# Moving the per-tile id staging from GpSimd to VectorE with padded ids, and running the second tile through the same pipelined tile body as the loop

A Trainium2 kernel in raw Bass, reviewed for correctness before it was run.

## The reference

~~~python
import numpy as np
import jax
import jax.numpy as jnp
def _softmax(x, axis=-1):
    return jax.nn.softmax(x, axis=axis)
def _gelu(x):
    return jax.nn.gelu(x, approximate=True)
def _silu(x):
    return jax.nn.silu(x)
def _sigmoid(x):
    return jax.nn.sigmoid(x)
def _layernorm(x, axis=-1, eps=1e-05):
    m = jnp.mean(x, axis=axis, keepdims=True)
    v = jnp.var(x, axis=axis, keepdims=True)
    return (x - m) / jnp.sqrt(v + eps)
def _scatter_add(tgt, idx, src, axis=0):
    return tgt.at[idx].add(src)
def _segment_sum(src, seg, n):
    return jax.ops.segment_sum(src, seg, n)
kernel_name = 'mk_dlrm_tower_d1_rec_r8_bd5c98'
def setup_inputs(seed: int=0):
    np.random.seed(seed)
    _w = jnp.asarray
    def _rec_inputs():
        import jax
        import jax.numpy as jnp
        _tk = jax.random.key(seed)
        dense_ctx = jax.random.normal(jax.random.fold_in(_tk, 190), (2048, 16), jnp.float32)
        ids = jnp.stack([jax.random.randint(jax.random.fold_in(_tk, 200 + f), (2048,), 0, v, jnp.int32) for f, v in enumerate([125000, 1250, 125000, 12500, 1250, 125000, 12500, 12500, 12500, 1000, 12500, 1250, 1000, 12500, 1250, 125000, 1000, 1000, 1250, 1250, 125000, 1250, 1250, 1000, 125000, 1250])], axis=1)
        tbl_0 = 0.05 * jax.random.normal(jax.random.fold_in(_tk, 500 + 0), (125000, 32), jnp.float32)
        tbl_1 = 0.05 * jax.random.normal(jax.random.fold_in(_tk, 500 + 1), (1250, 32), jnp.float32)
        tbl_2 = 0.05 * jax.random.normal(jax.random.fold_in(_tk, 500 + 2), (125000, 32), jnp.float32)
        tbl_3 = 0.05 * jax.random.normal(jax.random.fold_in(_tk, 500 + 3), (12500, 32), jnp.float32)
        tbl_4 = 0.05 * jax.random.normal(jax.random.fold_in(_tk, 500 + 4), (1250, 32), jnp.float32)
        tbl_5 = 0.05 * jax.random.normal(jax.random.fold_in(_tk, 500 + 5), (125000, 32), jnp.float32)
        tbl_6 = 0.05 * jax.random.normal(jax.random.fold_in(_tk, 500 + 6), (12500, 32), jnp.float32)
        tbl_7 = 0.05 * jax.random.normal(jax.random.fold_in(_tk, 500 + 7), (12500, 32), jnp.float32)
        tbl_8 = 0.05 * jax.random.normal(jax.random.fold_in(_tk, 500 + 8), (12500, 32), jnp.float32)
        tbl_9 = 0.05 * jax.random.normal(jax.random.fold_in(_tk, 500 + 9), (1000, 32), jnp.float32)
        tbl_10 = 0.05 * jax.random.normal(jax.random.fold_in(_tk, 500 + 10), (12500, 32), jnp.float32)
        tbl_11 = 0.05 * jax.random.normal(jax.random.fold_in(_tk, 500 + 11), (1250, 32), jnp.float32)
        tbl_12 = 0.05 * jax.random.normal(jax.random.fold_in(_tk, 500 + 12), (1000, 32), jnp.float32)
        tbl_13 = 0.05 * jax.random.normal(jax.random.fold_in(_tk, 500 + 13), (12500, 32), jnp.float32)
        tbl_14 = 0.05 * jax.random.normal(jax.random.fold_in(_tk, 500 + 14), (1250, 32), jnp.float32)
        tbl_15 = 0.05 * jax.random.normal(jax.random.fold_in(_tk, 500 + 15), (125000, 32), jnp.float32)
        tbl_16 = 0.05 * jax.random.normal(jax.random.fold_in(_tk, 500 + 16), (1000, 32), jnp.float32)
        tbl_17 = 0.05 * jax.random.normal(jax.random.fold_in(_tk, 500 + 17), (1000, 32), jnp.float32)
        tbl_18 = 0.05 * jax.random.normal(jax.random.fold_in(_tk, 500 + 18), (1250, 32), jnp.float32)
        tbl_19 = 0.05 * jax.random.normal(jax.random.fold_in(_tk, 500 + 19), (1250, 32), jnp.float32)
        tbl_20 = 0.05 * jax.random.normal(jax.random.fold_in(_tk, 500 + 20), (125000, 32), jnp.float32)
        tbl_21 = 0.05 * jax.random.normal(jax.random.fold_in(_tk, 500 + 21), (1250, 32), jnp.float32)
        tbl_22 = 0.05 * jax.random.normal(jax.random.fold_in(_tk, 500 + 22), (1250, 32), jnp.float32)
        tbl_23 = 0.05 * jax.random.normal(jax.random.fold_in(_tk, 500 + 23), (1000, 32), jnp.float32)
        tbl_24 = 0.05 * jax.random.normal(jax.random.fold_in(_tk, 500 + 24), (125000, 32), jnp.float32)
        tbl_25 = 0.05 * jax.random.normal(jax.random.fold_in(_tk, 500 + 25), (1250, 32), jnp.float32)
        _rk = jax.random.fold_in(_tk, 7)
        W_top1 = 0.0606339 * jax.random.normal(jax.random.fold_in(_tk, 801), (272, 512), jnp.float32)
        W_top2 = 0.0441942 * jax.random.normal(jax.random.fold_in(_tk, 802), (512, 256), jnp.float32)
        W_top3 = 0.0625 * jax.random.normal(jax.random.fold_in(_tk, 803), (256, 1), jnp.float32)
        b_top1 = jnp.zeros((512,), jnp.float32)
        b_top2 = jnp.zeros((256,), jnp.float32)
        return (dense_ctx, ids, tbl_0, tbl_1, tbl_2, tbl_3, tbl_4, tbl_5, tbl_6, tbl_7, tbl_8, tbl_9, tbl_10, tbl_11, tbl_12, tbl_13, tbl_14, tbl_15, tbl_16, tbl_17, tbl_18, tbl_19, tbl_20, tbl_21, tbl_22, tbl_23, tbl_24, tbl_25, W_top1, b_top1, W_top2, b_top2, W_top3)
    dense_ctx, ids, tbl_0, tbl_1, tbl_2, tbl_3, tbl_4, tbl_5, tbl_6, tbl_7, tbl_8, tbl_9, tbl_10, tbl_11, tbl_12, tbl_13, tbl_14, tbl_15, tbl_16, tbl_17, tbl_18, tbl_19, tbl_20, tbl_21, tbl_22, tbl_23, tbl_24, tbl_25, W_top1, b_top1, W_top2, b_top2, W_top3 = _rec_inputs()
    def _L0_rec_setup():
        import jax, jax.numpy as jnp
        import numpy as np
        M_FIELDS = 26
        H1 = 128
        H2 = 128
        BATCH = 256
        EMB_K = 32
        def _cin_layer(x_prev, x0, W, b):
            return jnp.einsum('bik,bjk,hij->bhk', x_prev, x0, W) + b[None, :, None]
        key = jax.random.key(seed)
        k0, k1, k2, k3, k4 = jax.random.split(key, 5)
        inputs = jax.random.normal(k0, (BATCH, M_FIELDS, EMB_K), dtype=jnp.float32)
        W1 = jax.random.normal(k1, (H1, M_FIELDS, M_FIELDS), dtype=jnp.float32) * 0.05
        b1 = jax.random.normal(k2, (H1,), dtype=jnp.float32) * 0.05
        W2 = jax.random.normal(k3, (H2, H1, M_FIELDS), dtype=jnp.float32) * 0.05
        b2 = jax.random.normal(k4, (H2,), dtype=jnp.float32) * 0.05
        return {'inputs': inputs, 'W1': W1, 'b1': b1, 'W2': W2, 'b2': b2}
    _L0_rec_all = _L0_rec_setup()
    _L0_rec_in = {k: v for k, v in _L0_rec_all.items() if k in ('W1', 'b1', 'W2', 'b2')}
    del _L0_rec_all
    return {'dense_ctx': dense_ctx, 'ids': ids, 'tbl_0': tbl_0, 'tbl_1': tbl_1, 'tbl_2': tbl_2, 'tbl_3': tbl_3, 'tbl_4': tbl_4, 'tbl_5': tbl_5, 'tbl_6': tbl_6, 'tbl_7': tbl_7, 'tbl_8': tbl_8, 'tbl_9': tbl_9, 'tbl_10': tbl_10, 'tbl_11': tbl_11, 'tbl_12': tbl_12, 'tbl_13': tbl_13, 'tbl_14': tbl_14, 'tbl_15': tbl_15, 'tbl_16': tbl_16, 'tbl_17': tbl_17, 'tbl_18': tbl_18, 'tbl_19': tbl_19, 'tbl_20': tbl_20, 'tbl_21': tbl_21, 'tbl_22': tbl_22, 'tbl_23': tbl_23, 'tbl_24': tbl_24, 'tbl_25': tbl_25, 'W_top1': W_top1, 'b_top1': b_top1, 'W_top2': W_top2, 'b_top2': b_top2, 'W_top3': W_top3, 'L0_rec_W1': _L0_rec_in['W1'], 'L0_rec_b1': _L0_rec_in['b1'], 'L0_rec_W2': _L0_rec_in['W2'], 'L0_rec_b2': _L0_rec_in['b2']}
def reference(dense_ctx, ids, tbl_0, tbl_1, tbl_2, tbl_3, tbl_4, tbl_5, tbl_6, tbl_7, tbl_8, tbl_9, tbl_10, tbl_11, tbl_12, tbl_13, tbl_14, tbl_15, tbl_16, tbl_17, tbl_18, tbl_19, tbl_20, tbl_21, tbl_22, tbl_23, tbl_24, tbl_25, W_top1, b_top1, W_top2, b_top2, W_top3, L0_rec_W1, L0_rec_b1, L0_rec_W2, L0_rec_b2):
    import jax
    import jax.numpy as jnp
    def _L0_rec_ref(inputs, W1, b1, W2, b2):
        import jax, jax.numpy as jnp
        import numpy as np
        M_FIELDS = 26
        H1 = 128
        H2 = 128
        BATCH = 256
        EMB_K = 32
        def _cin_layer(x_prev, x0, W, b):
            return jnp.einsum('bik,bjk,hij->bhk', x_prev, x0, W) + b[None, :, None]
        x1 = _cin_layer(inputs, inputs, W1, b1)
        x2 = _cin_layer(x1, inputs, W2, b2)
        res = jnp.concatenate([x1, x2], axis=1)
        return jnp.sum(res, axis=-1)
    e = jnp.stack([tbl_0[ids[:, 0]], tbl_1[ids[:, 1]], tbl_2[ids[:, 2]], tbl_3[ids[:, 3]], tbl_4[ids[:, 4]], tbl_5[ids[:, 5]], tbl_6[ids[:, 6]], tbl_7[ids[:, 7]], tbl_8[ids[:, 8]], tbl_9[ids[:, 9]], tbl_10[ids[:, 10]], tbl_11[ids[:, 11]], tbl_12[ids[:, 12]], tbl_13[ids[:, 13]], tbl_14[ids[:, 14]], tbl_15[ids[:, 15]], tbl_16[ids[:, 16]], tbl_17[ids[:, 17]], tbl_18[ids[:, 18]], tbl_19[ids[:, 19]], tbl_20[ids[:, 20]], tbl_21[ids[:, 21]], tbl_22[ids[:, 22]], tbl_23[ids[:, 23]], tbl_24[ids[:, 24]], tbl_25[ids[:, 25]]], axis=1)
    z = _L0_rec_ref(e, L0_rec_W1, L0_rec_b1, L0_rec_W2, L0_rec_b2)
    z = z.reshape(z.shape[0], -1)
    h = jnp.concatenate([z, dense_ctx], axis=1)
    h = jnp.maximum(h @ W_top1 + b_top1, 0.0)
    h = jnp.maximum(h @ W_top2 + b_top2, 0.0)
    y = h @ W_top3
    return y
_drawn_inputs = setup_inputs
def setup_inputs(seed=0):
    import zlib
    import numpy as np
    out = dict(_drawn_inputs(seed))
    spreads = {'b_top1': (0.0, 2.0), 'b_top2': (0.0, 0.8)}
    factors = {'tbl_0': 8.0,
     'tbl_1': 8.0,
     'tbl_2': 8.0,
     'tbl_3': 8.0,
     'tbl_4': 8.0,
     'tbl_5': 8.0,
     'tbl_6': 8.0,
     'tbl_7': 8.0,
     'tbl_8': 8.0,
     'tbl_9': 8.0,
     'tbl_10': 8.0,
     'tbl_11': 8.0,
     'tbl_12': 8.0,
     'tbl_13': 8.0,
     'tbl_14': 8.0,
     'tbl_15': 8.0,
     'tbl_16': 8.0,
     'tbl_17': 8.0,
     'tbl_18': 8.0,
     'tbl_19': 8.0,
     'tbl_20': 8.0,
     'tbl_21': 7.965,
     'tbl_22': 8.0,
     'tbl_23': 8.0,
     'tbl_24': 8.0,
     'tbl_25': 8.0,
     'L0_rec_W1': 7.993,
     'L0_rec_W2': 4.117,
     'dense_ctx': 5.896}
    for name, (base, spread) in spreads.items():
        noise = np.random.default_rng([zlib.crc32(name.encode()), seed]).standard_normal(out[name].shape)
        drawn = base * np.exp(spread * noise) if base else spread * noise
        out[name] = jnp.asarray(drawn.astype(out[name].dtype))
    for name, factor in factors.items():
        out[name] = (out[name] * factor).astype(out[name].dtype)
    return out
~~~

## The kernel before

This version passed the check below.

Parts that the change does not touch are left out, as marked.

~~~python
import concourse.bass as bass
from concourse import mybir
from contextlib import ExitStack
F32 = mybir.dt.float32
ALU = mybir.AluOpType
ACT = mybir.ActivationFunctionType
F16 = mybir.dt.float16
BF16 = mybir.dt.bfloat16
P = 128
TOKENS, FIELDS, EMB, DENSE = 2048, 26, 32, 16
H1, H2, TOP1, TOP2 = 128, 128, 512, 256
TILES = TOKENS // P
TILES_PER_BLOCK = 2
BLOCKS = TILES // TILES_PER_BLOCK
BLOCK = TILES_PER_BLOCK * P
G = P // EMB
STEPS = P // G
HALF = STEPS // 2
HALVES = 2 * TILES_PER_BLOCK
BANK_STEPS = 4
BANKS_PER_HALF = HALF // BANK_STEPS
BANKS_PER_TILE = 2 * BANKS_PER_HALF
BANKS_PER_BLOCK = TILES_PER_BLOCK * BANKS_PER_TILE
SMALL_FIELDS = (17,)
SMALL_ROWS = 1000
NSMALL = len(SMALL_FIELDS)
PER_PART = 8
SMALL_PARTS = SMALL_ROWS // PER_PART
SPLITS = 3
FIRST_SMALL = TILES_PER_BLOCK
SMALL_TILES = TILES - FIRST_SMALL
NA, NB_, NC = 9, 9, 8
A0, B0, C0 = 0, 9, 18
OFF_AB = [2 * sum(NA - x for x in range(d)) for d in range(NA)]
WITHIN_AB = NA * (NA + 1)
OFF_C = [WITHIN_AB + sum(NC - x for x in range(d)) for d in range(NC)]
WITHIN = WITHIN_AB + NC * (NC + 1) // 2
CROSS = NA * NB_
MIXED = NA + NB_
RAW_AB = CROSS + 1
SECOND = RAW_AB + MIXED
COLS = WITHIN + SECOND
ONE = FIELDS
FIELDS1 = FIELDS + 1
SECOND_FROM = 3
SECOND_FIELDS = FIELDS1 - SECOND_FROM
KEPT = NC + 1
ROW_B = NA * FIELDS
WID_B = FIELDS - B0
ROW_C = ROW_B + NB_ * WID_B
PAIRS = ROW_C + NC * NC
W = PAIRS + 1
GRAM_FIELDS = NC - 1
GRAM = GRAM_FIELDS * MIXED
ALL2 = SECOND + MIXED
ONE2, ONE1, SLOT_GRAM = NC, NC + 1, NC + 2
SLOTS = NC + 3
DENSE_PAIRS = [(a, b) for a in range(SPLITS) for b in range(SPLITS) if a + b < 2 * SPLITS - 2]
STACK = len(DENSE_PAIRS)
def build(nc, dense_ctx, ids, tables, w_top1, b_top1, w_top2, b_top2, w_top3, w1, b1, w2, b2, out):
    ctx = ExitStack()
    with ctx:
        def sb(name, shape, dt=F32):
            return ctx.enter_context(nc.sbuf_tensor(name, shape, dt))
        def sem(name):
            return ctx.enter_context(nc.semaphore(name))
        ids_all = sb("ids_all", [P, TILES, FIELDS], mybir.dt.int32)
        ids_now = sb("ids_now", [P, TILES_PER_BLOCK, FIELDS], mybir.dt.int32)
        rows = [sb(f"rows{i}", [P, FIELDS * EMB]) for i in range(2)]
        raw = sb("raw", [P, STEPS, FIELDS])
        sums_flat = sb("sums", [P, FIELDS1 * W])
        sums = sums_flat[:, :].rearrange("p (j c) -> p j c", c=W)
        pairs = [sb(f"pairs{i}", [P, HALF, COLS])[:, :, :] for i in range(2)]
        diag = [sb(f"diag{i}", [P, HALF, FIELDS1, G])[:, :, :, :] for i in range(2)]
        at = 0
        for i in range(2):
            pairs.append(sums_flat[:, at:at + HALF * COLS].rearrange("p (t c) -> p t c", c=COLS))
            at += HALF * COLS
            diag.append(sums_flat[:, at:at + HALF * FIELDS1 * G].rearrange(
# ... lines 80 to 97 left out
        bias_top2 = sb("bias_top2", [P, TOP2 // P])
        dense_rows = sb("dense_rows", [P, TILES, DENSE])
        late = sb("late", [P, max(FIELDS1 * WITHIN, 8 * BLOCK)])
        z = late[:, 0:2 * BLOCK].rearrange("p (m n) -> p m n", n=BLOCK)
# ... lines 102 to 110 left out
        dense_parts = dense_all[:, TOKENS // 2:TOKENS].bitcast(BF16).rearrange(
            "p (t s d) -> p t s d", s=STACK, d=DENSE)
        dense_w = sb("dense_w", [P, TOP1], BF16)
        identity_b = sb("identity_b", [P, P], BF16)
        y_now = sb("y_now", [1, BLOCK])
        found = sb("found", [P, SMALL_TILES, NSMALL * EMB])
        identity16 = sb("identity16", [P, P], F16)
        ids16 = sb("ids16", [P, TILES, NSMALL], F16)
        row_int = sb("row_int", [P, PER_PART], mybir.dt.int32)
        row_of = sb("row_of", [P, PER_PART])
        early = late[0:SMALL_PARTS, :]
        at = 0
        small_rows = early[:, at:at + NSMALL * PER_PART * EMB]
        at += NSMALL * PER_PART * EMB
        small_parts = early[:, at:at + NSMALL * PER_PART * SPLITS * EMB // 2].bitcast(BF16).rearrange(
            "p (f a s k) -> p f a s k", f=NSMALL, a=PER_PART, s=SPLITS)
        at += NSMALL * PER_PART * SPLITS * EMB // 2
        onehot = []
        for i in range(2):
            onehot.append(early[:, at:at + PER_PART * NSMALL * P // 2].bitcast(BF16).rearrange(
                "p (a f n) -> p a f n", f=NSMALL, n=P))
            at += PER_PART * NSMALL * P // 2
        ids_wide = dense_all[0:SMALL_PARTS, 0:SMALL_TILES * NSMALL * P // 2].bitcast(F16).rearrange(
            "p (t n) -> p t n", n=NSMALL * P)
        acc_first = [ctx.enter_context(nc.psum_tensor(f"acc_first{i}", [P, 512], F32)) for i in range(2)]
        acc_second = [ctx.enter_context(nc.psum_tensor(f"acc_second{i}", [P, 512], F32)) for i in range(2)]
        acc_z = [ctx.enter_context(nc.psum_tensor(f"acc_z{i}", [P, 512], F32)) for i in range(2)]
        acc_mlp = [ctx.enter_context(nc.psum_tensor(f"acc_mlp{i}", [P, 512], F32)) for i in range(2)]
        ring = acc_z + acc_mlp
        ids_loaded = sem("ids_loaded")
        ids_copied = sem("ids_copied")
        w1_loaded = sem("w1_loaded")
        w2_loaded = sem("w2_loaded")
        dense_loaded = sem("dense_loaded")
        small_loaded = sem("small_loaded")
        identity_ready = sem("identity_ready")
        identity_ones = sem("identity_ones")
        identity_b_ready = sem("identity_b_ready")
        consts_ready = sem("consts_ready")
        pair_w_ready = sem("pair_w_ready")
        pair_w_raw = sem("pair_w_raw")
        ring_filled = sem("ring_filled")
        ring_emptied = sem("ring_emptied")
        wide_step = sem("wide_step")
        wide_ready = sem("wide_ready")
# ... lines 156 to 158 left out
        top_split = sem("top_split")
        dense_w_loaded = sem("dense_w_loaded")
        gathered = [sem(f"gathered{i}") for i in range(2)]
        tiles_begun = sem("tiles_begun")
        rows_free = sem("rows_free")
        raw_ready = sem("raw_ready")
        half_ready = sem("half_ready")
        triples_done = sem("triples_done")
        triples_copied = sem("triples_copied")
        row_int_ready = sem("row_int_ready")
        small_consts = sem("small_consts")
        small_rows_loaded = sem("small_rows_loaded")
        small_split = sem("small_split")
# ... lines 172 to 188 left out
        SUMS_FROM = W2_FROM + len(w2_jobs)
        WIDE1_FROM = SUMS_FROM + FIELDS
        WIDE2_FROM = WIDE1_FROM + len(wide1_jobs)
        DENSE_FROM = WIDE2_FROM + len(wide2_jobs)
        JOBS = DENSE_FROM + len(dense_jobs)
        MLP_AFTER = {0: 0, 1: 1, 2: 2, 3: 3, 5: 4, BANKS_PER_TILE - 1: 5}
        assert NA == BANKS_PER_TILE + 1
        LOOK_UP_FROM = 3
        RES1, RES2 = TOP1 // P, TOP2 // P
        RESULTS = RES1 + RES2 + 1
        OWN_COPIES = 2 * (NA + NB_ + NC)
        HALF_STEPS = G + 1 + NA + NC + 1
        def pair_column(l0, d):
            return OFF_C[d] if l0 == C0 else OFF_AB[d] + (NB_ - d) * (l0 == B0)
        def pair_run(c0, num, row, wid, n, d):
            return sums[:, c0:c0 + num, row + d:row + d + (wid + 1) * (n - d - 1) + 1:wid + 1]
        def through(i, q, each, more=0):
            return i * (TILES_PER_BLOCK * each) + (q * each + more)
        def columns(q):
            q %= TILES_PER_BLOCK
            return slice(P * q, P * (q + 1))
        def wait_for(eng, semaphore, value):
            if not isinstance(value, int) or value > 0:
                eng.wait_ge(semaphore, value)
        block = ctx.enter_context(nc.Block())
        @block.sync
        def _(sp):
            by_lane = ids.rearrange("(n t g) f -> g t n f", g=G, t=STEPS)
            for g in range(G):
                sp.dma_start(ids_all[EMB * g:EMB * (g + 1), :, :], by_lane[g]).then_inc(ids_loaded, 16)
            for n, f in enumerate(SMALL_FIELDS):
                sp.dma_start(small_rows[:, PER_PART * EMB * n:PER_PART * EMB * (n + 1)],
                             tables[f].rearrange("(p a) k -> p (a k)", a=PER_PART)).then_inc(small_rows_loaded, 16)
            sp.dma_start(w2_rows, w2).then_inc(w2_loaded, 16)
            sp.dma_start(w1_rows[:, :], w1.rearrange("i l m -> i (l m)")).then_inc(w1_loaded, 16)
            sp.dma_start(pair_w[:, PAIRS:W], b1.rearrange("(p o) -> p o", o=1)).then_inc(w1_loaded, 16)
            sp.dma_start(dense_rows[:, :, :], dense_ctx.rearrange("(n p) d -> p n d", p=P)).then_inc(
                dense_loaded, 16)
            for dst, src in (
                (bias[:, 0:1], b1.rearrange("(p o) -> p o", o=1)),
                (bias[:, 1:2], b2.rearrange("(p o) -> p o", o=1)),
                (bias_top1[:, :], b_top1.rearrange("(m p) -> p m", p=P)),
# ... lines 231 to 235 left out
            ):
                sp.dma_start(dst, src, allow_slow_non_contiguous=True).then_inc(small_loaded, 16)
            def store_y(t):
                sp.wait_ge(mlp_copied, (t + 1) * RESULTS)
                sp.dma_start(out.rearrange("n o -> o n")[:, P * t:P * (t + 1)],
                             y_now[:, columns(t)]).then_inc(y_stored, 16)
            for t in range(TILES):
                cols = columns(t)
                sp.wait_ge(triples_copied, 2 * BANKS_PER_TILE * (t + 1))
                for c in range(GRAM_FIELDS):
                    sp.dma_start(gram[MIXED * c:MIXED * (c + 1), cols],
                                 trip2[RAW_AB:RAW_AB + MIXED, c, cols]).then_inc(gram_ready, 16)
                sp.dma_start(trip2[SECOND:ALL2, NC, cols],
                             trip2[RAW_AB:RAW_AB + MIXED, NC - 1, cols]).then_inc(gram_ready, 16)
                if t == 0:
                    sp.wait_ge(top_split, 2 * SPLITS - 1)
                    for n, (_a, b) in enumerate(DENSE_PAIRS):
                        sp.dma_start(dense_w[DENSE * n:DENSE * (n + 1), :], top_parts[:, b, :]).then_inc(dense_w_loaded, 16)
                else:
                    store_y(t - 1)
            store_y(TILES - 1)
            sp.wait_ge(y_stored, 16 * TILES)
        @block.gpsimd
        def _(pool):
            nc.gpsimd.memset(identity[:, :], 1.0).then_inc(identity_ones, 1)
            pool.wait_ge(identity_ones, 1)
            nc.gpsimd.affine_select(out=identity[:, :], in_=identity[:, :], compare_op=ALU.is_equal,
                                    fill=0.0, base=0, pattern=[[-1, P]],
                                    channel_multiplier=1).then_inc(identity_ready, 1)
            nc.gpsimd.iota(row_int[:, :], pattern=[[1, PER_PART]], base=0,
                           channel_multiplier=PER_PART).then_inc(row_int_ready, 1)
            pool.wait_ge(ids_loaded, 16 * G)
            def gather_block(i, fields):
                for q in range(TILES_PER_BLOCK):
                    wait_for(pool, rows_free, i * TILES_PER_BLOCK + (q - 1))
                    nc.gpsimd.tensor_copy(ids_now[:, q, :], ids_all[:, i * TILES_PER_BLOCK + q, :]).then_inc(
                        ids_copied, 1)
                    pool.wait_ge(ids_copied, i * TILES_PER_BLOCK + (q + 1))
                    pool.sem_inc(tiles_begun, 1)
                    for f in fields:
                        nc.gpsimd.indirect_dma_start(
                            out=rows[q % 2][:, EMB * f:EMB * (f + 1)], out_offset=None, in_=tables[f],
                            in_offset=bass.IndirectOffsetOnAxis(ids_now[:, q, f:f + 1], 0),
                        ).then_inc(gathered[q % 2], 16)
            gather_block(0, range(FIELDS))
            with pool.Fori(1, BLOCKS) as i:
                gather_block(i, [f for f in range(FIELDS) if f not in SMALL_FIELDS])
        @block.vector
        def _(dve):
            def set_diag(n):
                for h in (n, n + 1):
                    nc.vector.memset(diag[h].rearrange("p t j g -> p (t j g)").bitcast(BF16), 0.0).then_inc(consts_ready, 1)
                dve.wait_ge(consts_ready, 1 + n * (1 + G) + 2)
                for h in (n, n + 1):
                    for g in range(G):
                        nc.vector.memset(diag[h][EMB * g:EMB * (g + 1), :, ONE, g], 1.0).then_inc(consts_ready, 1)
                dve.wait_ge(consts_ready, 1 + (n + 2) * (1 + G))
            def set_ones(n):
                for h in (n, n + 1):
                    nc.vector.memset(pairs[h][:, :, WITHIN + CROSS:WITHIN + RAW_AB], 1.0).then_inc(ones_ready, 1)
                dve.wait_ge(ones_ready, n + 2)
            dve.wait_ge(row_int_ready, 1)
            nc.vector.tensor_copy(row_of[:, :], row_int[:, :]).then_inc(small_consts, 1)
            dve.wait_ge(identity_ready, 1)
            nc.vector.tensor_copy(identity16[:, :], identity[:, :]).then_inc(small_consts, 1)
            nc.vector.tensor_copy(identity_b[:, :], identity[:, :]).then_inc(identity_b_ready, 1)
            dve.wait_ge(ids_loaded, 16 * G)
            for n, f in enumerate(SMALL_FIELDS):
                nc.vector.tensor_copy(ids16[:, :, n], ids_all[:, :, f]).then_inc(small_consts, 1)
            nc.vector.memset(wide2[:, :, :], 0.0).then_inc(consts_ready, 1)
            set_diag(0)
            dve.wait_ge(w1_loaded, 32)
            lm = w1_rows[:, :].rearrange("p (l m) -> p l m", m=FIELDS)
            ml = w1_rows[:, :].rearrange("p (m l) -> p l m", l=FIELDS)
            for l0, n, wid, at in ((A0, NA, FIELDS, 0), (B0, NB_, WID_B, ROW_B), (C0, NC, NC, ROW_C)):
                m0 = FIELDS - wid
                nc.vector.tensor_tensor(
                    pair_w[:, at:at + n * wid].rearrange("p (l m) -> p l m", m=wid),
                    lm[:, l0:l0 + n, m0:FIELDS], ml[:, l0:l0 + n, m0:FIELDS], ALU.add).then_inc(pair_w_raw, 1)
            dve.wait_ge(pair_w_raw, 3)
            for l0, n, wid, at in ((A0, NA, FIELDS, 0), (B0, NB_, WID_B, ROW_B), (C0, NC, NC, ROW_C)):
# ... lines 317 to 328 left out
            def make_weights():
                dve.wait_ge(ring_emptied, WIDE1_FROM)
                settle()
                def strided(first, stride, n, lo, num, by):
# ... lines 333 to 377 left out
                dve.wait_ge(small_loaded, 16 * 8)
                nc.vector.tensor_scalar(bias[:, :], bias[:, :], float(EMB), None, ALU.mult).then_inc(wide_ready, 1)
            def split_small():
                dve.wait_ge(small_rows_loaded, 16 * NSMALL)
                left = small_rows.rearrange("p (f a k) -> p f a k", f=NSMALL, a=PER_PART)
                for n in range(SPLITS):
                    nc.vector.tensor_copy(small_parts[:, :, :, n, :], left).then_inc(small_split, 1)
                    dve.wait_ge(small_split, 2 * n + 1)
                    if n < SPLITS - 1:
                        nc.vector.tensor_tensor(left, left, small_parts[:, :, :, n, :],
                                                ALU.subtract).then_inc(small_split, 1)
                        dve.wait_ge(small_split, 2 * n + 2)
            def split_dense():
                dve.wait_ge(dense_loaded, 16)
                at = 0
                for a in range(SPLITS):
# ... lines 394 to 402 left out
                    at += num
            def split_top():
                dve.wait_ge(small_loaded, 16 * 8)
                for b in range(SPLITS):
# ... lines 407 to 415 left out
                    nc.vector.tensor_scalar(onehot[n % 2][:, a, :, :].rearrange("p f n -> p (f n)"),
                                            ids_wide[:, n, :], row_of[0:SMALL_PARTS, a:a + 1], None,
                                            ALU.is_equal).then_inc(onehot_ready, 1)
            def add_parts(n):
                dve.wait_ge(small_done, n + 1)
                nc.vector.tensor_reduce(
                    found[:, n, :].rearrange("p (f k) -> p f k", f=NSMALL),
                    acc_first[n % 2][:, 0:NSMALL * SPLITS * EMB].rearrange(
                        "p (f s k) -> p f k s", f=NSMALL, s=SPLITS),
                    mybir.AxisListType.X, ALU.add).then_inc(small_copied, 1)
            def product_tile(i, q, first=False):
                dve.wait_ge(gathered[q], i * (16 * (FIELDS - NSMALL)) + 16 * FIELDS)
                if not first:
                    n = i * TILES_PER_BLOCK + (q - FIRST_SMALL)
                    f = SMALL_FIELDS[0]
                    nc.vector.tensor_copy(rows[q][:, EMB * f:EMB * (f + NSMALL)],
                                          found[:, n, :]).then_inc(found_copied, 1)
                    dve.wait_ge(found_copied, n + 1)
                wait_for(dve, half_ready, i * (HALVES * HALF_STEPS) + 2 * q * HALF_STEPS)
                nc.vector.transpose(raw[:, :, :].rearrange("p t f -> p f t"),
                                    rows[q % 2][:, :].rearrange("p (f t) -> p f t", t=EMB)
                                    ).then_inc(raw_ready, 1)
                dve.wait_ge(raw_ready, i * TILES_PER_BLOCK + (q + 1))
                dve.sem_inc(rows_free, 1)
                for h in range(2):
                    x = raw[:, HALF * h:HALF * (h + 1), :]
                    ab = x[:, :, A0:C0].rearrange("p t (s l) -> p t s l", s=2)
                    half = 2 * q + h
                    dst = pairs[half]
                    wait_for(dve, triples_done, i * BANKS_PER_BLOCK + (BANKS_PER_HALF * (half + 1) - BANKS_PER_BLOCK))
                    for g in range(G):
                        lanes = slice(EMB * g, EMB * (g + 1))
                        nc.vector.tensor_copy(diag[half][lanes, :, 0:FIELDS, g], x[lanes]).then_inc(half_ready, 1)
                    nc.vector.tensor_copy(dst[:, :, WITHIN + RAW_AB:COLS], x[:, :, A0:C0]).then_inc(half_ready, 1)
# ... lines 450 to 462 left out
            split_small()
            dve.wait_ge(ring_emptied, W2_FROM)
            for n in range(SMALL_TILES + 1):
                if n < SMALL_TILES:
                    find_rows(n)
                if n >= 1:
                    add_parts(n - 1)
            dve.wait_ge(ring_filled, SUMS_FROM)
            set_ones(0)
            product_tile(0, 0, first=True)
            make_weights()
            dve.wait_ge(wide_own, OWN_COPIES)
            set_diag(2)
            set_ones(2)
            product_tile(0, 1, first=True)
            split_dense()
            split_top()
            with dve.Fori(1, BLOCKS) as i:
                for q in range(TILES_PER_BLOCK):
                    product_tile(i, q)
        @block.tensor
        def _(pe):
            pe.wait_ge(identity_ready, 1)
            def take_bank(n):
                if n >= len(ring):
                    pe.wait_ge(ring_emptied, n - len(ring) + 1)
                return ring[n % len(ring)]
            def look_up(n):
                pe.wait_ge(onehot_ready, (n + 1) * PER_PART)
                wait_for(pe, small_copied, n - 1)
                for f in range(NSMALL):
                    for a in range(PER_PART):
                        ins = nc.tensor.matmul(
                            acc_first[n % 2][:, SPLITS * EMB * f:SPLITS * EMB * (f + 1)], onehot[n % 2][:, a, f, :],
                            small_parts[:, f, a].rearrange("p s k -> p (s k)"),
                            start=(a == 0), stop=(a == PER_PART - 1))
                ins.then_inc(small_done, 1)
            pe.wait_ge(small_consts, 2 + NSMALL)
            for n, job in enumerate(ids_jobs):
                bank = take_bank(n)
                for x, t in enumerate(job):
                    for f in range(NSMALL):
                        at = P * (NSMALL * x + f)
                        ins = nc.tensor.matmul(
                            bank[0:SMALL_PARTS, at:at + P],
                            ids16[:, FIRST_SMALL + t, f:f + 1].broadcast_to([P, SMALL_PARTS]),
                            identity16[:, :], start=True, stop=True)
                ins.then_inc(ring_filled, 1)
            pe.wait_ge(w2_loaded, 16)
            for n, job in enumerate(w2_jobs):
                bank = take_bank(W2_FROM + n)
                for x, j in enumerate(job):
                    ins = nc.tensor.transpose(bank[:, P * x:P * (x + 1)], w2_rows[:, :, j], identity[:, :])
                ins.then_inc(ring_filled, 1)
            pe.wait_ge(pair_w_ready, 3)
            for j in range(FIELDS):
                bank = take_bank(SUMS_FROM + j)
                pe.wait_ge(ring_emptied, W2_FROM + j // 4 + 1)
                nc.tensor.matmul(bank[:, 0:W], w2_t[:, j, :], pair_w[:, :], start=True, stop=True).then_inc(
                    ring_filled, 1)
                if LOOK_UP_FROM <= j < LOOK_UP_FROM + SMALL_TILES:
                    look_up(j - LOOK_UP_FROM)
            def weights_by_feature():
                pe.wait_ge(wide_ready, 1)
                pe.wait_ge(wide_own, OWN_COPIES)
                for n, job in enumerate(wide1_jobs):
                    bank = take_bank(WIDE1_FROM + n)
# ... lines 530 to 532 left out
                for n, job in enumerate(wide2_jobs):
# ... lines 534 to 536 left out
                    ins.then_inc(ring_filled, 1)
                pe.wait_ge(ring_emptied, DENSE_FROM)
                pe.wait_ge(small_loaded, 16 * 8)
            def dense_by_feature():
                pe.wait_ge(dense_split, 2 * SPLITS - 1)
                pe.wait_ge(identity_b_ready, 1)
                for n, job in enumerate(dense_jobs):
                    if n >= 2:
                        pe.wait_ge(ring_emptied, DENSE_FROM + n - 1)
                    for x, t in enumerate(job):
                        ins = nc.tensor.matmul(acc_mlp[n % 2][:, P * x:P * (x + 1)],
                                               dense_parts[:, t, :, :].rearrange("p s d -> p (s d)"),
                                               identity_b[:, :], start=True, stop=True)
                    ins.then_inc(ring_filled, 1)
            def triple_banks(i, n):
                half, s = divmod(n, BANKS_PER_HALF)
                if s == 0:
                    pe.wait_ge(half_ready, i * (HALVES * HALF_STEPS) + HALF_STEPS * (half + 1))
                wait_for(pe, triples_copied, i * (2 * BANKS_PER_BLOCK) + 2 * (n - 1))
                for x in range(BANK_STEPS):
                    t = BANK_STEPS * s + x
# ... lines 558 to 566 left out
                ins.then_inc(triples_done, 1)
            def layer_sums(i, q):
                cols = columns(q)
                pe.wait_ge(triples_copied, through(i, q + 1, 2 * BANKS_PER_TILE))
                for j in range(FIELDS):
                    nc.tensor.matmul(acc_z[1][:, cols], weights1[0:WITHIN, j, :], trip1[0:WITHIN, j, cols],
# ... lines 573 to 576 left out
                nc.tensor.matmul(acc_z[1][:, cols], weights2[0:SECOND, ONE2, :], trip2[0:SECOND, NC, cols],
                                 start=False, stop=True).then_inc(z_done, 1)
                pe.wait_ge(gram_ready, through(i, q + 1, 16 * NC))
                nc.tensor.matmul(acc_z[0][:, cols], weights1[0:WITHIN, ONE, :], trip1[0:WITHIN, ONE, cols],
                                 start=True, stop=False)
                nc.tensor.matmul(acc_z[0][:, cols], weights2[0:GRAM, SLOT_GRAM, :], gram[0:GRAM, cols],
                                 start=False, stop=False)
                nc.tensor.matmul(acc_z[0][:, cols], weights2[0:ALL2, ONE1, :], trip2[0:ALL2, NC, cols],
                                 start=False, stop=True).then_inc(z_done, 1)
            def mlp_result(i, q, r):
                cols = columns(q)
                def copied(n):
                    return through(i, q, RESULTS, n)
                acc = acc_mlp[r % 2]
                if r < RES1:
                    if r == 0:
                        pe.wait_ge(z_copied, through(i, q, 2, 2))
                    wait_for(pe, mlp_copied, copied(max(r - 1, 0)))
                    chunk = slice(P * r, P * (r + 1))
                    nc.tensor.matmul(acc[:, cols], top1[:, 0, chunk], z[:, 0, cols], start=True, stop=False)
                    nc.tensor.matmul(acc[:, cols], top1[:, 1, chunk], z[:, 1, cols], start=False, stop=False)
                    ins = nc.tensor.matmul(acc[:, cols], dense_w[:, chunk],
                                           dense_t[:, bass.ds(through(i, q, P), P)], start=False, stop=True)
                elif r < RES1 + RES2:
                    pe.wait_ge(mlp_copied, copied(RES1))
                    m = r - RES1
                    for k in range(RES1):
                        ins = nc.tensor.matmul(acc[:, cols], top2[:, k, P * m:P * (m + 1)], hid1[:, k, cols],
                                               start=(k == 0), stop=(k == RES1 - 1))
                else:
                    pe.wait_ge(mlp_copied, copied(RES1 + RES2))
                    for k in range(RES2):
                        ins = nc.tensor.matmul(acc[0:1, cols], top3[:, k:k + 1], hid2[:, k, cols],
                                               start=(k == 0), stop=(k == RES2 - 1))
                ins.then_inc(mlp_done, 1)
            pe.wait_ge(small_copied, SMALL_TILES)
            for n in range(BANKS_PER_TILE):
                triple_banks(0, n)
            weights_by_feature()
            layer_sums(0, 0)
            for n in range(BANKS_PER_TILE, BANKS_PER_BLOCK):
                triple_banks(0, n)
            dense_by_feature()
            pe.wait_ge(ring_emptied, JOBS)
            pe.wait_ge(dense_w_loaded, 16 * STACK)
            for r in range(RESULTS - 1):
                mlp_result(0, 0, r)
            layer_sums(0, 1)
            mlp_result(0, 0, RESULTS - 1)
            with pe.Fori(1, BLOCKS) as i:
                for q in range(TILES_PER_BLOCK):
                    for n in range(BANKS_PER_TILE):
                        triple_banks(i, BANKS_PER_TILE * q + n)
                        if n in MLP_AFTER:
                            mlp_result(i, q - 1, MLP_AFTER[n])
                    layer_sums(i, q)
                    mlp_result(i, q - 1, RESULTS - 1)
            for r in range(RESULTS):
                mlp_result(BLOCKS, -1, r)
        @block.scalar
        def _(act):
            def filled(n):
                act.wait_ge(ring_filled, n + 1)
                return ring[n % len(ring)]
            for n, job in enumerate(ids_jobs):
                bank = filled(n)
                nc.scalar.copy(ids_wide[:, job[0]:job[-1] + 1, :],
                               bank[0:SMALL_PARTS, 0:NSMALL * P * len(job)].rearrange("p (t n) -> p t n", n=NSMALL * P)
                               ).then_inc(ring_emptied, 1)
            for n, job in enumerate(w2_jobs):
                bank = filled(W2_FROM + n)
                nc.scalar.copy(w2_t[:, job[0]:job[-1] + 1, :],
                               bank[:, 0:P * len(job)].rearrange("p (j h) -> p j h", h=P)).then_inc(ring_emptied, 1)
            for j in range(FIELDS):
                bank = filled(SUMS_FROM + j)
                nc.scalar.copy(sums[:, j, :], bank[:, 0:W]).then_inc(ring_emptied, 1)
            def weights_by_feature():
                for n, job in enumerate(wide1_jobs):
                    bank = filled(WIDE1_FROM + n)
                    nc.scalar.copy(weights1[0:WITHIN, job[0]:job[-1] + 1, :],
                                   bank[0:WITHIN, 0:P * len(job)].rearrange("p (j h) -> p j h", h=P)
                                   ).then_inc(ring_emptied, 1)
                for n, job in enumerate(wide2_jobs):
                    bank = filled(WIDE2_FROM + n)
                    nc.scalar.copy(weights2[0:GRAM, job[0]:job[-1] + 1, :],
                                   bank[0:GRAM, 0:P * len(job)].rearrange("p (j h) -> p j h", h=P)
                                   ).then_inc(ring_emptied, 1)
                act.wait_ge(small_loaded, 16 * 8)
            def dense_by_feature():
                for n in range(len(dense_jobs)):
                    act.wait_ge(ring_filled, DENSE_FROM + n + 1)
                    nc.scalar.copy(dense_t[:, 4 * P * n:4 * P * (n + 1)], acc_mlp[n % 2][:, :]).then_inc(ring_emptied, 1)
            def await_sums():
                act.wait_ge(small_done, SMALL_TILES)
                act.wait_ge(ring_emptied, WIDE1_FROM)
                act.wait_ge(wide_step, 1)
            def own_weights(d):
                for l0, n, row, wid in ((A0, NA, 0, FIELDS), (B0, NB_, ROW_B, WID_B), (C0, NC, ROW_C, NC)):
                    if d < n:
                        at = pair_column(l0, d)
                        for c0, num in ((l0, n), (ONE, 1)):
                            nc.scalar.copy(wide1[:, c0:c0 + num, at:at + n - d],
                                           pair_run(c0, num, row, wid, n, d)).then_inc(wide_own, 1)
            def copy_triples(i, n):
                q, first = divmod(n, BANKS_PER_TILE)
                if first == 0:
                    wait_for(act, z_done, through(i, q, 2, -2))
                act.wait_ge(triples_done, i * BANKS_PER_BLOCK + (n + 1))
                tokens = slice(BANK_STEPS * G * n, BANK_STEPS * G * (n + 1))
                nc.scalar.copy(
# ... lines 687 to 693 left out
                ).then_inc(triples_copied, 1)
            def copy_sums(i, q):
                cols = columns(q)
                for n, m in enumerate((1, 0)):
                    act.wait_ge(z_done, through(i, q, 2, n + 1))
                    nc.scalar.activation(z[:, m, cols], acc_z[m][:, cols], ACT.Identity,
                                         bias=bias[:, m:m + 1]).then_inc(z_copied, 1)
            def copy_result(i, q, r):
                cols = columns(q)
                act.wait_ge(mlp_done, through(i, q, RESULTS, r + 1))
                if r < RES1:
                    ins = nc.scalar.activation(hid1[:, r, cols], acc_mlp[r % 2][:, cols], ACT.Relu,
                                               bias=bias_top1[:, r:r + 1])
                elif r < RES1 + RES2:
                    m = r - RES1
                    ins = nc.scalar.activation(hid2[:, m, cols], acc_mlp[r % 2][:, cols], ACT.Relu,
                                               bias=bias_top2[:, m:m + 1])
                else:
                    wait_for(act, y_stored, through(i, q, 16))
                    ins = nc.scalar.copy(y_now[:, cols], acc_mlp[r % 2][0:1, cols])
                ins.then_inc(mlp_copied, 1)
            await_sums()
            own_weights(0)
            for n in range(BANKS_PER_TILE):
                copy_triples(0, n)
                own_weights(n + 1)
            weights_by_feature()
            copy_sums(0, 0)
            for n in range(BANKS_PER_TILE, BANKS_PER_BLOCK):
                copy_triples(0, n)
            dense_by_feature()
            for r in range(RESULTS - 1):
                copy_result(0, 0, r)
            copy_sums(0, 1)
            copy_result(0, 0, RESULTS - 1)
            with act.Fori(1, BLOCKS) as i:
                for q in range(TILES_PER_BLOCK):
                    for n in range(BANKS_PER_TILE):
                        copy_triples(i, BANKS_PER_TILE * q + n)
                        if n in MLP_AFTER:
                            copy_result(i, q - 1, MLP_AFTER[n])
                    copy_sums(i, q)
                    copy_result(i, q - 1, RESULTS - 1)
            for r in range(RESULTS):
                copy_result(BLOCKS, -1, r)
_INS = (["dense_ctx", "ids"] + [f"tbl_{f}" for f in range(FIELDS)]
        + ["W_top1", "b_top1", "W_top2", "b_top2", "W_top3", "L0_rec_W1", "L0_rec_b1", "L0_rec_W2", "L0_rec_b2"])
def kernel(**inputs):
    import numpy as _np
    import concourse.bacc as _bacc
    from concourse import mybir as _mybir
    from concourse.bass_utils import run_bass_kernel_spmd as _run
    nc = _bacc.Bacc("TRN2", target_bir_lowering=False, num_devices=1)
    arrays, args = {}, []
    for name in _INS:
        a = _np.ascontiguousarray(inputs[name])
        arrays[f"in_{name}"] = a
        args.append(nc.dram_tensor(f"in_{name}", a.shape, _mybir.dt.from_np(a.dtype), kind="ExternalInput").ap())
    y = nc.dram_tensor("out_y", (TOKENS, 1), _mybir.dt.float32, kind="ExternalOutput").ap()
# ... lines 753 to 756 left out
~~~

## The change

The change takes the per-tile copy of lookup ids off the GpSimd queue. GpSimd stages the first two tiles itself. After that VectorE, once a tile's gathers have landed, copies the ids of the tile two ahead into the freed half of `ids_now`. `ids_all` gains two zeroed tiles so the last block's look-ahead copy stays in bounds. The dense-feature preparation moves earlier, so that tile 1 uses the same interleaved `tile(i, q)` body on TensorE and ScalarE as the steady loop.

~~~diff
--- before.py
+++ after.py
@@ -63,9 +63,9 @@
         def sb(name, shape, dt=F32):
             return ctx.enter_context(nc.sbuf_tensor(name, shape, dt))
         def sem(name):
             return ctx.enter_context(nc.semaphore(name))
-        ids_all = sb("ids_all", [P, TILES, FIELDS], mybir.dt.int32)
+        ids_all = sb("ids_all", [P, TILES + TILES_PER_BLOCK, FIELDS], mybir.dt.int32)
         ids_now = sb("ids_now", [P, TILES_PER_BLOCK, FIELDS], mybir.dt.int32)
         rows = [sb(f"rows{i}", [P, FIELDS * EMB]) for i in range(2)]
         raw = sb("raw", [P, STEPS, FIELDS])
         sums_flat = sb("sums", [P, FIELDS1 * W])
@@ -138,8 +138,9 @@
         acc_mlp = [ctx.enter_context(nc.psum_tensor(f"acc_mlp{i}", [P, 512], F32)) for i in range(2)]
         ring = acc_z + acc_mlp
         ids_loaded = sem("ids_loaded")
         ids_copied = sem("ids_copied")
+        ids_padded = sem("ids_padded")
         w1_loaded = sem("w1_loaded")
         w2_loaded = sem("w2_loaded")
         dense_loaded = sem("dense_loaded")
         small_loaded = sem("small_loaded")
@@ -214,9 +215,9 @@
         @block.sync
         def _(sp):
             by_lane = ids.rearrange("(n t g) f -> g t n f", g=G, t=STEPS)
             for g in range(G):
-                sp.dma_start(ids_all[EMB * g:EMB * (g + 1), :, :], by_lane[g]).then_inc(ids_loaded, 16)
+                sp.dma_start(ids_all[EMB * g:EMB * (g + 1), 0:TILES, :], by_lane[g]).then_inc(ids_loaded, 16)
             for n, f in enumerate(SMALL_FIELDS):
                 sp.dma_start(small_rows[:, PER_PART * EMB * n:PER_PART * EMB * (n + 1)],
                              tables[f].rearrange("(p a) k -> p (a k)", a=PER_PART)).then_inc(small_rows_loaded, 16)
             sp.dma_start(w2_rows, w2).then_inc(w2_loaded, 16)
@@ -266,18 +267,18 @@
                            channel_multiplier=PER_PART).then_inc(row_int_ready, 1)
             pool.wait_ge(ids_loaded, 16 * G)
             def gather_block(i, fields):
                 for q in range(TILES_PER_BLOCK):
-                    wait_for(pool, rows_free, i * TILES_PER_BLOCK + (q - 1))
-                    nc.gpsimd.tensor_copy(ids_now[:, q, :], ids_all[:, i * TILES_PER_BLOCK + q, :]).then_inc(
-                        ids_copied, 1)
-                    pool.wait_ge(ids_copied, i * TILES_PER_BLOCK + (q + 1))
+                    wait_for(pool, rows_free, through(i, q, 1, -1))
+                    pool.wait_ge(ids_copied, through(i, q, 1, 1))
                     pool.sem_inc(tiles_begun, 1)
                     for f in fields:
                         nc.gpsimd.indirect_dma_start(
                             out=rows[q % 2][:, EMB * f:EMB * (f + 1)], out_offset=None, in_=tables[f],
                             in_offset=bass.IndirectOffsetOnAxis(ids_now[:, q, f:f + 1], 0),
                         ).then_inc(gathered[q % 2], 16)
+            for q in range(TILES_PER_BLOCK):
+                nc.gpsimd.tensor_copy(ids_now[:, q, :], ids_all[:, q, :]).then_inc(ids_copied, 1)
             gather_block(0, range(FIELDS))
             with pool.Fori(1, BLOCKS) as i:
                 gather_block(i, [f for f in range(FIELDS) if f not in SMALL_FIELDS])
         @block.vector
@@ -298,11 +299,12 @@
             nc.vector.tensor_copy(row_of[:, :], row_int[:, :]).then_inc(small_consts, 1)
             dve.wait_ge(identity_ready, 1)
             nc.vector.tensor_copy(identity16[:, :], identity[:, :]).then_inc(small_consts, 1)
             nc.vector.tensor_copy(identity_b[:, :], identity[:, :]).then_inc(identity_b_ready, 1)
+            nc.vector.memset(ids_all[:, TILES:TILES + TILES_PER_BLOCK, :], 0).then_inc(ids_padded, 1)
             dve.wait_ge(ids_loaded, 16 * G)
             for n, f in enumerate(SMALL_FIELDS):
-                nc.vector.tensor_copy(ids16[:, :, n], ids_all[:, :, f]).then_inc(small_consts, 1)
+                nc.vector.tensor_copy(ids16[:, :, n], ids_all[:, 0:TILES, f]).then_inc(small_consts, 1)
             nc.vector.memset(wide2[:, :, :], 0.0).then_inc(consts_ready, 1)
             set_diag(0)
             dve.wait_ge(w1_loaded, 32)
             lm = w1_rows[:, :].rearrange("p (l m) -> p l m", m=FIELDS)
@@ -424,8 +426,11 @@
                         "p (f s k) -> p f k s", f=NSMALL, s=SPLITS),
                     mybir.AxisListType.X, ALU.add).then_inc(small_copied, 1)
             def product_tile(i, q, first=False):
                 dve.wait_ge(gathered[q], i * (16 * (FIELDS - NSMALL)) + 16 * FIELDS)
+                dve.wait_ge(ids_padded, 1)
+                nc.vector.tensor_copy(ids_now[:, q, :], ids_all[:, through(i, q, 1, TILES_PER_BLOCK), :]).then_inc(
+                    ids_copied, 1)
                 if not first:
                     n = i * TILES_PER_BLOCK + (q - FIRST_SMALL)
                     f = SMALL_FIELDS[0]
                     nc.vector.tensor_copy(rows[q][:, EMB * f:EMB * (f + NSMALL)],
@@ -473,11 +478,11 @@
             make_weights()
             dve.wait_ge(wide_own, OWN_COPIES)
             set_diag(2)
             set_ones(2)
+            split_top()
+            split_dense()
             product_tile(0, 1, first=True)
-            split_dense()
-            split_top()
             with dve.Fori(1, BLOCKS) as i:
                 for q in range(TILES_PER_BLOCK):
                     product_tile(i, q)
         @block.tensor
@@ -608,30 +613,28 @@
                     for k in range(RES2):
                         ins = nc.tensor.matmul(acc[0:1, cols], top3[:, k:k + 1], hid2[:, k, cols],
                                                start=(k == 0), stop=(k == RES2 - 1))
                 ins.then_inc(mlp_done, 1)
+            def tile(i, q):
+                for n in range(BANKS_PER_TILE):
+                    triple_banks(i, BANKS_PER_TILE * q + n)
+                    if n in MLP_AFTER:
+                        if isinstance(i, int) and n == 0:
+                            pe.wait_ge(ring_emptied, JOBS)
+                            pe.wait_ge(dense_w_loaded, 16 * STACK)
+                        mlp_result(i, q - 1, MLP_AFTER[n])
+                layer_sums(i, q)
+                mlp_result(i, q - 1, RESULTS - 1)
             pe.wait_ge(small_copied, SMALL_TILES)
             for n in range(BANKS_PER_TILE):
                 triple_banks(0, n)
             weights_by_feature()
             layer_sums(0, 0)
-            for n in range(BANKS_PER_TILE, BANKS_PER_BLOCK):
-                triple_banks(0, n)
             dense_by_feature()
-            pe.wait_ge(ring_emptied, JOBS)
-            pe.wait_ge(dense_w_loaded, 16 * STACK)
-            for r in range(RESULTS - 1):
-                mlp_result(0, 0, r)
-            layer_sums(0, 1)
-            mlp_result(0, 0, RESULTS - 1)
+            tile(0, 1)
             with pe.Fori(1, BLOCKS) as i:
                 for q in range(TILES_PER_BLOCK):
-                    for n in range(BANKS_PER_TILE):
-                        triple_banks(i, BANKS_PER_TILE * q + n)
-                        if n in MLP_AFTER:
-                            mlp_result(i, q - 1, MLP_AFTER[n])
-                    layer_sums(i, q)
-                    mlp_result(i, q - 1, RESULTS - 1)
+                    tile(i, q)
             for r in range(RESULTS):
                 mlp_result(BLOCKS, -1, r)
         @block.scalar
         def _(act):
@@ -711,30 +714,27 @@
                 else:
                     wait_for(act, y_stored, through(i, q, 16))
                     ins = nc.scalar.copy(y_now[:, cols], acc_mlp[r % 2][0:1, cols])
                 ins.then_inc(mlp_copied, 1)
+            def tile(i, q):
+                for n in range(BANKS_PER_TILE):
+                    copy_triples(i, BANKS_PER_TILE * q + n)
+                    if n in MLP_AFTER:
+                        copy_result(i, q - 1, MLP_AFTER[n])
+                copy_sums(i, q)
+                copy_result(i, q - 1, RESULTS - 1)
             await_sums()
             own_weights(0)
             for n in range(BANKS_PER_TILE):
                 copy_triples(0, n)
                 own_weights(n + 1)
             weights_by_feature()
             copy_sums(0, 0)
-            for n in range(BANKS_PER_TILE, BANKS_PER_BLOCK):
-                copy_triples(0, n)
             dense_by_feature()
-            for r in range(RESULTS - 1):
-                copy_result(0, 0, r)
-            copy_sums(0, 1)
-            copy_result(0, 0, RESULTS - 1)
+            tile(0, 1)
             with act.Fori(1, BLOCKS) as i:
                 for q in range(TILES_PER_BLOCK):
-                    for n in range(BANKS_PER_TILE):
-                        copy_triples(i, BANKS_PER_TILE * q + n)
-                        if n in MLP_AFTER:
-                            copy_result(i, q - 1, MLP_AFTER[n])
-                    copy_sums(i, q)
-                    copy_result(i, q - 1, RESULTS - 1)
+                    tile(i, q)
             for r in range(RESULTS):
                 copy_result(BLOCKS, -1, r)
 _INS = (["dense_ctx", "ids"] + [f"tbl_{f}" for f in range(FIELDS)]
         + ["W_top1", "b_top1", "W_top2", "b_top2", "W_top3", "L0_rec_W1", "L0_rec_b1", "L0_rec_W2", "L0_rec_b2"])
~~~

## The check

The check is the build for the chip, then a run in the instruction-level simulator with its race detector on. The run must end, and the outputs must be finite and agree with the reference within bounds. The ways it can end:

A. it passes
B. a data race: two accesses to the same memory (SBUF, PSUM or DRAM) that nothing orders, a PSUM bank conflict among them
C. a semaphore race: a wait that different increments can meet, or an increment or clear that is not ordered with a wait and can change what the wait sees
D. deadlock or hang: instructions wait on each other for ever, whether the build finds the cycle, the simulator stops, or the run times out
E. NaN or inf turns up in an output or on the way
F. wrong values: finite, but they differ from the reference by more than the check allows
G. a read of memory that was never written or still holds another tile's data, or an access out of bounds
H. the build refuses the kernel: no space, an operand or instruction that the hardware rules do not allow, or a check of the builder such as low-precision accumulation
I. the chip stops the program with an error

## The review, before the run

**ids_copied counts.** GpSimd's two opening copies give 2, and each `product_tile(i, q)` adds 1. After tile (i, q) the total is 2 + 2i + q + 1. The gather of (i+1, q) waits for `through(i+1, q, 1, 1)` = 2i + q + 3, so the totals match. GpSimd depends only on VectorE's work two tiles back, so there is no cycle.

**ids_copied ordering: least trusted.** This semaphore now has two incrementing engines. Call GpSimd's copies P1 and P2, and VectorE's first copy D1.
- GpSimd runs P1, P2, wait ≥1, the tile 0 gathers, wait ≥2, then the tile 1 gathers.
- D1 follows `gathered[0]` ≥ 416. That depends on tile 0's gathers, which were released by wait ≥1, meaning P1 only.
- Nothing waits for P2 to complete before those gathers are issued. Program order on GpSimd does not supply completion; the old code waited for each copy before its gathers.
- Formally, wait ≥2 can be met by P1+P2 or by P1+D1. In the second case the tile 1 gathers read `ids_now[:, 1, :]` with P2 unordered.
- D1 is also unordered with wait ≥2 itself.

In time P2 finishes long before D1, so values should be right. A detector that reasons about ordering can still object. Waiting for 2 before the first gather, or a separate semaphore for VectorE, would close it. With either, later waits are sound: D1, D2 and so on are in order on one engine, and D2 follows wait ≥2 through `gathered[1]`.

**ids_now reuse.** VectorE overwrites half q only after `gathered[q]` reaches 416 + 400i. That is 26 gathers in block 0 and 25 in each later block, so all readers are done. Safe.

**Padding.** The largest index is 7·2 + 1 + 2 = 17, against 18 tiles. The memset covers 16 and 17, `ids_padded` is awaited, and the DMAs write only `0:TILES`. Ids stay below 2^24, so a VectorE copy is exact. The padded ids are never gathered.

**rows / rows_free.** The wait value 2i + q − 1 is unchanged.

**VectorE order.** `split_top` and `split_dense` now precede `product_tile(0, 1)`. They wait on their own loads. The waits visible in the old `product_tile(0, 1)` ordered VectorE after nothing on TensorE or ScalarE, so no visible ordering is lost. `dense_parts` uses columns 1024–2047 and `ids_wide` uses 0–895. Hidden aliases of `top_parts` remain a small doubt.

**Deadlock.** `dense_by_feature` needs `dense_split` ≥ 5, which no longer sits behind `product_tile(0, 1)`. `dense_w_loaded` needs 16 `triples_copied` plus `top_split`, both produced without tile 1. SP issues tile 1's gram copies before `store_y(0)`, so `layer_sums(0, 1)` can finish and result 6 follows. TensorE and ScalarE call results in the same order, 0–5 inside the banks and 6 after the sums.

**PSUM.**
- The dense jobs use `acc_mlp` after `ring_emptied` ≥ DENSE_FROM, with reuse guarded by DENSE_FROM + n − 1.
- The first MLP result waits for JOBS.
- `layer_sums(0, 1)` follows `mlp_result(0, 0, 0)`, which waited `z_copied` ≥ 2, so ScalarE has left both `acc_z` banks.
- `acc_first` and `acc_second` keep the two-deep `triples_copied` guard.

**gram_ready.** Tile 1's DMAs need triple banks issued after `layer_sums(0, 0)` has waited for 128, so they cannot satisfy that wait.

**trip, z, hid, y_now.** Tile 1 uses columns 128–255. Reuse at tile 2 is guarded by `z_done` ≥ 2 for trip, by ScalarE's `mlp_done` waits for z and hid, and by `y_stored` for y_now.

**Control.** `isinstance(i, int)` fires the two startup waits once, at (0, 1). Inside `Fori` the index is a register expression and they are skipped.

**Space.** `ids_all` grows by 208 bytes per partition. SBUF is already tight, but the growth is small.

**Numerics.** The arithmetic is unchanged.

A 39, B 7, C 43, D 2, E 1, F 2, G 2, H 3, I 1.

Forecast: C

## The result

The version failed with a semaphore race.

~~~text
SemaphoreRace: DVE (I-798) increments semaphore 101:ids_copied from 2 to 3 and is not ordered after Pool (I-345)'s wait for it >= 2, which can be met by Pool (I-263) (incremented it to 2) and also by this update: on hardware the wait may pass after either.
~~~

## The repair

A later version passed the same check. Against the failing version:

~~~diff
--- before.py
+++ after.py
@@ -134,18 +134,19 @@
             "p (t n) -> p t n", n=NSMALL * P)
         acc_first = [ctx.enter_context(nc.psum_tensor(f"acc_first{i}", [P, 512], F32)) for i in range(2)]
         acc_second = [ctx.enter_context(nc.psum_tensor(f"acc_second{i}", [P, 512], F32)) for i in range(2)]
         acc_z = [ctx.enter_context(nc.psum_tensor(f"acc_z{i}", [P, 512], F32)) for i in range(2)]
         acc_mlp = [ctx.enter_context(nc.psum_tensor(f"acc_mlp{i}", [P, 512], F32)) for i in range(2)]
         ring = acc_z + acc_mlp
         ids_loaded = sem("ids_loaded")
         ids_copied = sem("ids_copied")
         ids_padded = sem("ids_padded")
+        first_ids = sem("first_ids")
         w1_loaded = sem("w1_loaded")
         w2_loaded = sem("w2_loaded")
         dense_loaded = sem("dense_loaded")
         small_loaded = sem("small_loaded")
         identity_ready = sem("identity_ready")
         identity_ones = sem("identity_ones")
         identity_b_ready = sem("identity_b_ready")
         consts_ready = sem("consts_ready")
         pair_w_ready = sem("pair_w_ready")
@@ -263,27 +264,30 @@
             nc.gpsimd.affine_select(out=identity[:, :], in_=identity[:, :], compare_op=ALU.is_equal,
                                     fill=0.0, base=0, pattern=[[-1, P]],
                                     channel_multiplier=1).then_inc(identity_ready, 1)
             nc.gpsimd.iota(row_int[:, :], pattern=[[1, PER_PART]], base=0,
                            channel_multiplier=PER_PART).then_inc(row_int_ready, 1)
             pool.wait_ge(ids_loaded, 16 * G)
             def gather_block(i, fields):
                 for q in range(TILES_PER_BLOCK):
                     wait_for(pool, rows_free, through(i, q, 1, -1))
-                    pool.wait_ge(ids_copied, through(i, q, 1, 1))
+                    if isinstance(i, int):
+                        pool.wait_ge(first_ids, q + 1)
+                    else:
+                        pool.wait_ge(ids_copied, through(i, q, 1, -1))
                     pool.sem_inc(tiles_begun, 1)
                     for f in fields:
                         nc.gpsimd.indirect_dma_start(
                             out=rows[q % 2][:, EMB * f:EMB * (f + 1)], out_offset=None, in_=tables[f],
                             in_offset=bass.IndirectOffsetOnAxis(ids_now[:, q, f:f + 1], 0),
                         ).then_inc(gathered[q % 2], 16)
             for q in range(TILES_PER_BLOCK):
-                nc.gpsimd.tensor_copy(ids_now[:, q, :], ids_all[:, q, :]).then_inc(ids_copied, 1)
+                nc.gpsimd.tensor_copy(ids_now[:, q, :], ids_all[:, q, :]).then_inc(first_ids, 1)
             gather_block(0, range(FIELDS))
             with pool.Fori(1, BLOCKS) as i:
                 gather_block(i, [f for f in range(FIELDS) if f not in SMALL_FIELDS])
         @block.vector
         def _(dve):
             def set_diag(n):
                 for h in (n, n + 1):
                     nc.vector.memset(diag[h].rearrange("p t j g -> p (t j g)").bitcast(BF16), 0.0).then_inc(consts_ready, 1)
                 dve.wait_ge(consts_ready, 1 + n * (1 + G) + 2)
~~~

## Which parts matter

Each of these was run through the same check:

- only the part of the repair at lines 143 to 143 (from `w1_loaded = sem("w1_loaded")`) of the failing version: failed with a semaphore race, as before
- the repair without its part at lines 272 to 272 (from `pool.wait_ge(ids_copied, through(i, q, 1, 1))`) of the failing version: deadlocked ("DeadlockException: Deadlock detected! / simulate(): machine quiescent with 52 timeline(s) still parked — deadlock: /   core 0 I-1495: parked on DeviceAcquire { device: Engine { engine: PE, component: WAIT_STAGE }, role: OTHER, parts: DeviceParts { mask: 65535, mode: 0 } }")
- the repair without its part at lines 280 to 280 (from `nc.gpsimd.tensor_copy(ids_now[:, q, :], ids_all[:, q, :]).then_inc(ids`) of the failing version: deadlocked ("DeadlockException: Deadlock detected! / simulate(): machine quiescent with 52 timeline(s) still parked — deadlock: /   core 0 I-1491: parked on DeviceAcquire { device: Engine { engine: PE, component: WAIT_STAGE }, role: OTHER, parts: DeviceParts { mask: 65535, mode: 0 } }")

## Why

**Cause.** `ids_copied` has two engines incrementing it. GpSimd's opening loop raises it twice: `nc.gpsimd.tensor_copy(ids_now[:, q, :], ids_all[:, q, :]).then_inc(ids_copied, 1)`. Call these P1 and P2. VectorE raises it once in every `product_tile`. Call the one in `product_tile(0, 0)` D1.

In `gather_block(0, ...)` the line `pool.wait_ge(ids_copied, through(i, q, 1, 1))` asks for 1 at q = 0 and 2 at q = 1. Inside the loop the values start at 3, so the message's wait for 2 is the one before tile 1's gathers. The `rows_free` waits ask for -1 and 0 there, and `wait_for` skips both.

**How the message comes about.**
- The wait for 1 needs one increment, which P1 supplies. Tile 0's gathers follow it.
- D1 sits behind `dve.wait_ge(gathered[q], ...)` at 416, which those 26 gathers supply. D1 is therefore ordered after P1, but after neither P2 nor the wait for 2.
- If P2 completes first, the count is 2 and D1 takes it from 2 to 3, as the tool prints.
- If D1 came first, P1 plus D1 would make 2. The wait would pass with P2 outstanding, and tile 1's gathers would read `ids_now[:, 1, :]` with nothing ordering them after its copy.

The kernel before had only GpSimd incrementing this semaphore, and it waited for each copy before the gathers that used it.

**What removes it.** Three parts act together.
- The opening copies now increment `first_ids`.
- Block 0 waits with `pool.wait_ge(first_ids, q + 1)`. Only P1 and P2 can reach 2 there, and D1 no longer counts.
- The loop waits for `through(i, q, 1, -1)`, which is 2i + q - 1. `product_tile(i - 1, q)` brings VectorE's own count to 2(i - 1) + q + 1, the same number. Without GpSimd's two increments the old offset would be two too high.

This is a cure. Tile 1's gathers now follow P2 whatever the timing.

**What the runs of parts show.**
- The declaration alone leaves the same race.
- Without the change to the waits, the run deadlocks. By the code, GpSimd comes first to its wait for `ids_copied` ≥ 1, ahead of tile 0's gathers. The first increment left to meet it is D1, which stands behind `gathered[0]` ≥ 416, and those gathers are behind GpSimd's wait.
- Without the change to the copies, the run deadlocks too. Block 0 waits on `first_ids`, which nothing increments.

So the changed waits and the changed copies are both needed, with the declaration that names the semaphore. The padding of `ids_all`, the earlier `split_top` and `split_dense`, and the shared `tile(i, q)` are in the passing version unaltered and have nothing to do with the fault.

**Not settled.** The deadlock messages print a parked PE instruction, not the cause, so the two explanations above are read from the code. Keeping one semaphore and waiting for 2 before tile 0's gathers would also put D1 after that wait. This was not run.

## On a chip

Harm is possible in principle but unlikely: tile 1's gathers would use wrong ids only if P2 were still unfinished when D1 landed, and D1 comes after all 26 of tile 0's gathers and much startup work on VectorE. The Trainium skill's GPSIMD Engine Reference says that consecutive Pool instructions are no barrier between the eight cores, so queue order alone does not prove that P2 has finished. No chip run is shown.

## The review in hindsight

The review was right, and the deciding step was "Formally, wait ≥2 can be met by P1+P2 or by P1+D1." It came from asking which increments D1 really depends on. D1 follows `gathered[0]`, tile 0's gathers need only the wait for 1, and so P2 is left out of the chain. The tool's message names the same increment by P2, the same wait and the same VectorE update.

The review did not stop at the matching totals, which agree on every trip and would have hidden the fault. It also proposed two remedies. The repair is in effect one of them: it separates the two engines' increments, giving the new semaphore to GpSimd's copies.

The one weakness is the spread of chances, 43 for C against 39 for A. Having found a wait that two different increments can meet, with no line ordering them, the review still gave "In time P2 finishes long before D1" almost equal weight. That bears on the values, but the check's race detector judges ordering.

## What to carry to other kernels

When work moves from one engine to another, list every engine that increments each semaphore involved. Matching totals are not enough: for each wait, ask whether an increment from the second engine could replace one expected from the first. Check that the second engine's increment is ordered after the increments that wait expects from the first, for instance by standing behind the wait itself; standing behind an earlier wait with a lower value does not show this. If the increments are split onto a new semaphore, move the producers and the waits together and recompute the wait offsets; here, leaving out either side deadlocked.
